# A change to a kernel

A Trainium2 kernel in Tile for eight cores. Each change is traced through the code before it is run; then its result is given, and at the end why.

## The inputs

From the reference program:

~~~python
kernel_name = 'mk_conv_preact_d2_conv_nchw384_25aa02'
def setup_float32(seed: int = 0):
    np.random.seed(seed)
    _w = jnp.asarray
    def _rec_inputs():
        import jax
        import jax.numpy as jnp
        _gk = jax.random.key(0)
        x = -0.0001538 + 1 * jax.random.normal(jax.random.fold_in(_gk, 1), (4, 384, 64, 64), jnp.float32)
        return x
    x = _rec_inputs()
    def _L0_conv_setup():
        import jax, jax.numpy as jnp
        import numpy as np
        DIM = 384
        D_STATE = 16
        D_CONV = 4
        EXPAND = 2
        D_INNER = EXPAND * DIM
        DT_RANK = DIM // 16
        B_SZ, H_SP, W_SP = (4, 64, 64)
        def _silu(v):
            return v * jax.nn.sigmoid(v)
        key = jax.random.key(0)
        ks = jax.random.split(key, 12)
        s = lambda k, shape, scale: jax.random.normal(k, shape, dtype=jnp.float32) * scale
        x = jax.random.normal(ks[0], (B_SZ, DIM, H_SP, W_SP), dtype=jnp.float32)
        inputs = {'x': x, 'ln_w': jnp.ones((DIM,), jnp.float32), 'ln_b': jnp.zeros((DIM,), jnp.float32), 'in_proj_w': s(ks[1], (2 * D_INNER, DIM), DIM ** (-0.5)), 'conv_w': s(ks[2], (D_INNER, 1, D_CONV), D_CONV ** (-0.5)), 'conv_b': s(ks[3], (D_INNER,), 0.02), 'x_proj_w': s(ks[4], (DT_RANK + 2 * D_STATE, D_INNER), D_INNER ** (-0.5)), 'dt_w': s(ks[5], (D_INNER, DT_RANK), DT_RANK ** (-0.5)), 'dt_b': s(ks[6], (D_INNER,), 0.5) - 4.0, 'A_log': jnp.log(jnp.broadcast_to(jnp.arange(1, D_STATE + 1, dtype=jnp.float32), (D_INNER, D_STATE))), 'D': jnp.ones((D_INNER,), jnp.float32), 'out_proj_w': s(ks[7], (DIM, D_INNER), D_INNER ** (-0.5))}
        return inputs
    _L0_conv_all = _L0_conv_setup()
    _L0_conv_in = {k: v for k, v in _L0_conv_all.items() if k in ('ln_w', 'ln_b', 'in_proj_w', 'conv_w', 'conv_b', 'x_proj_w', 'dt_w', 'dt_b', 'A_log', 'D', 'out_proj_w', )}
    del _L0_conv_all
    def _L1_conv_setup():
        import jax, jax.numpy as jnp
        import numpy as np
        K, P, S, HEADS = (3, 1, 2, 12)
        key = jax.random.key(0)
        ks = jax.random.split(key, 6)
        B, C, H, W = (8, 384, 64, 64)
        k4h = K ** 4 * HEADS
        return {'x': jax.random.normal(ks[0], (B, C, H, W), jnp.float32), 'attn_w': jax.random.normal(ks[1], (k4h, C), jnp.float32) * 0.02, 'attn_b': jnp.zeros((k4h,), jnp.float32), 'conv_w': jax.random.normal(ks[2], (K * K * C, C), jnp.float32) * np.sqrt(2.0 / (K * K * C)), 'proj_w': jax.random.normal(ks[3], (C, C), jnp.float32) * 0.02, 'proj_b': jnp.zeros((C,), jnp.float32)}
    _L1_conv_all = _L1_conv_setup()
    _L1_conv_in = {k: v for k, v in _L1_conv_all.items() if k in ('attn_w', 'attn_b', 'conv_w', 'proj_w', 'proj_b', )}
    del _L1_conv_all
    return {
        "x": x,
        "L0_conv_ln_w": _L0_conv_in["ln_w"],
        "L0_conv_ln_b": _L0_conv_in["ln_b"],
        "L0_conv_in_proj_w": _L0_conv_in["in_proj_w"],
        "L0_conv_conv_w": _L0_conv_in["conv_w"],
        "L0_conv_conv_b": _L0_conv_in["conv_b"],
        "L0_conv_x_proj_w": _L0_conv_in["x_proj_w"],
        "L0_conv_dt_w": _L0_conv_in["dt_w"],
        "L0_conv_dt_b": _L0_conv_in["dt_b"],
        "L0_conv_A_log": _L0_conv_in["A_log"],
        "L0_conv_D": _L0_conv_in["D"],
        "L0_conv_out_proj_w": _L0_conv_in["out_proj_w"],
        "L1_conv_attn_w": _L1_conv_in["attn_w"],
        "L1_conv_attn_b": _L1_conv_in["attn_b"],
        "L1_conv_conv_w": _L1_conv_in["conv_w"],
        "L1_conv_proj_w": _L1_conv_in["proj_w"],
        "L1_conv_proj_b": _L1_conv_in["proj_b"],
    }
def setup_inputs():
    return {k: jnp.asarray(v).astype(jnp.bfloat16) for k, v in setup_float32(0).items()}
~~~

## The kernel

This version passes the check below. Parts that the changes do not touch are left out, as marked.

~~~python
import numpy as np
import concourse.bass as bass
from concourse import mybir
from concourse.kernels.custom_comms import collective
BF = mybir.dt.bfloat16
F32 = mybir.dt.float32
ALU = mybir.AluOpType
ACT = mybir.ActivationFunctionType
AX = mybir.AxisListType
ET = mybir.EngineType
T = 512
NCH = 8
NS = 16
HEADS = 12
PAIRS = [[0, 1], [2, 3], [4, 5], [6, 7]]
# ... lines 16 to 27 left out
def kernel(tc, ins, outs):
    nc = tc.nc
    out = outs[0]
    sync = nc.sync
    V, S, G, PE = nc.vector, nc.scalar, nc.gpsimd, nc.tensor
    pid = sync.partition_id()
    hb = pid % 2
    c = np.arange(384)
    gm = (c[:, None] // 12 == c[None, :] // 12).astype(np.float32)
    gmask_d = nc.inline_tensor(gm.reshape(3, 128, 384), name="gmask")
    ident_d = nc.inline_tensor(_bf16(np.eye(128)), name="identc")
    flag = np.zeros((2, 128, 4), np.float32)
    flag[0, :, 0] = 1.0
    flag[1, :, 1] = 1.0
    flag[0, :, 2] = 1.0
    flag[1, :8, 2] = 1.0
    flag_d = nc.inline_tensor(flag, name="flagc")
# ... lines 45 to 50 stand in the diff
    projT_d = nc.dram_tensor("projT_d", [128, 3, 384], BF, kind="Internal")
    im = np.zeros((128, 14), np.float32)
    for i in range(14):
        im[9 * i:9 * i + 9, i] = 1.0
    imask_d = nc.inline_tensor(im, name="imaskc")
    v_d = nc.dram_tensor("v_d", [544, 9, 384], BF, kind="Internal")
    at_d = nc.dram_tensor("at_d", [544, 9, 108], BF, kind="Internal")
    gat_d = [nc.dram_tensor(f"gat{t}_d", [128, 8, 1536], BF, kind="Internal") for t in range(4)]
    X1_d = nc.dram_tensor("x1pad", [384, 68 * 64], BF, kind="Internal")
    with tc.sbuf_pool(name="keep", bufs=1) as keep:
        ident = keep.tile([128, 128], BF, name="ident")
        sync.dma_start(out=ident[:], in_=ident_d[:, :])
        flags = keep.tile([128, 4], F32, name="flags")
        sync.dma_start(out=flags[:], in_=flag_d[bass.ds(hb, 1), :, :].rearrange("a p f -> p (a f)"))
        ones_col = keep.tile([128, 1], BF, name="ones_col")
        V.memset(ones_col[:], 1.0)
# ... lines 67 to 72 left out
        st2 = keep.tile([128, 3, NCH, 6], F32, name="st2")
        def gn_coeffs(pool, psum, mv, tag):
# ... lines 75 to 78 left out
            V.tensor_tensor(sq[:], mv[:, :, 0], mv[:, :, 0], ALU.mult)
            V.tensor_copy(e[:, :, 0], mv[:, :, 0])
            V.tensor_tensor(e[:, :, 1], mv[:, :, 1], sq[:], ALU.add)
            gp = psum.tile([128, 512], F32, name="m")
            for ct in range(3):
                for kt in range(3):
                    PE.matmul(gp[:, 2 * ct:2 * ct + 2], gmask[:, kt, 128 * ct:128 * ct + 128], e[:, kt, :],
                              start=(kt == 0), stop=(kt == 2))
            g = pool.tile([128, 3, 2], F32, name=f"g_{tag}")
            V.tensor_scalar(g[:].rearrange("p a b -> p (a b)"), gp[:, 0:6], 1.0 / 12.0, None, ALU.mult)
            var = pool.tile([128, 3], F32, name=f"var_{tag}")
            V.tensor_tensor(sq[:], g[:, :, 0], g[:, :, 0], ALU.mult)
# ... lines 91 to 93 left out
            S.activation(std[:], var[:], ACT.Sqrt, bias=epsc[:])
            s = pool.tile([128, 3], F32, name=f"s_{tag}")
            V.reciprocal(s[:], std[:])
            b = pool.tile([128, 3], F32, name=f"b_{tag}")
            V.tensor_tensor(b[:], g[:, :, 0], s[:], ALU.mult)
            V.tensor_scalar(b[:], b[:], -1.0, None, ALU.mult)
            return s, b
        with tc.sbuf_pool(name="mw", bufs=1) as mw:
            inT = mw.tile([128, 3, 1152], BF, name="inT")
            wb = mw.tile([128, 9], F32, name="wb")
            xpT = mw.tile([128, 6, 56], BF, name="xpT")
            dtT = mw.tile([24, 384], BF, name="dtT")
            outT = mw.tile([128, 3, 384], BF, name="outT")
            cdiag = mw.tile([128, 6, 4, 128], BF, name="cdiag")
            convb = mw.tile([128, 6], F32, name="convb")
            dtb = mw.tile([128, 3], F32, name="dtb")
            aneg = mw.tile([128, 3, NS], F32, name="aneg")
            ddiag = mw.tile([128, 3, 128], BF, name="ddiag")
# ... lines 112 to 121 stand in the diff
                sync.dma_start(out=lnb[:], in_=ins["L0_conv_ln_b"].rearrange("(t p) -> p t", p=128))
                lnw32 = pw.tile([128, 3], F32, name="lnw32")
                V.tensor_copy(lnw32[:], lnw[:])
                wn = pw.tile([128, 9, 384], BF, name="wn")
                W = ins["L0_conv_in_proj_w"]
                for i, off in enumerate((hb * 384, (1 - hb) * 384, 768 + hb * 384)):
                    sync.dma_start(out=wn[:, 3 * i:3 * i + 3, :],
                                   in_=W[bass.ds(off, 384), :].rearrange("(t p) c -> p t c", p=128))
                xpn = pw.tile([56, 2, 384], BF, name="xpn")
                for i, off in enumerate((hb * 384, (1 - hb) * 384)):
                    sync.dma_start(out=xpn[:, i, :], in_=ins["L0_conv_x_proj_w"][:, bass.ds(off, 384)])
                cwn = pw.tile([128, 6, 4], BF, name="cwn")
                cbn = pw.tile([128, 6], BF, name="cbn")
                for i, off in enumerate((hb * 384, (1 - hb) * 384)):
                    sync.dma_start(out=cwn[:, 3 * i:3 * i + 3, :],
                                   in_=ins["L0_conv_conv_w"][bass.ds(off, 384), 0, :].rearrange("(t p) k -> p t k", p=128))
                    sync.dma_start(out=cbn[:, 3 * i:3 * i + 3],
                                   in_=ins["L0_conv_conv_b"][bass.ds(off, 384)].rearrange("(t p) -> p t", p=128))
                dtn = pw.tile([128, 3, 24], BF, name="dtn")
                sync.dma_start(out=dtn[:], in_=ins["L0_conv_dt_w"].rearrange("(t p) r -> p t r", p=128))
                dtbn = pw.tile([128, 3], BF, name="dtbn")
                sync.dma_start(out=dtbn[:], in_=ins["L0_conv_dt_b"].rearrange("(t p) -> p t", p=128))
                aln = pw.tile([128, 3, NS], BF, name="aln")
                sync.dma_start(out=aln[:], in_=ins["L0_conv_A_log"].rearrange("(t p) n -> p t n", p=128))
                dn = pw.tile([128, 3], BF, name="dn")
                sync.dma_start(out=dn[:], in_=ins["L0_conv_D"].rearrange("(t p) -> p t", p=128))
                on = pw.tile([128, 3, 384], BF, name="on")
                sync.dma_start(out=on[:], in_=ins["L0_conv_out_proj_w"].rearrange("(t p) d -> p t d", p=128))
                g_all = pw.tile([128, 3, 4096], BF, name="g_all")
                for ct in range(3):
                    for q in range(2):
                        sync.dma_start(out=g_all[:, ct, 2048 * q:2048 * q + 2048],
                                       in_=xin[ct, :, 2048 * q:2048 * q + 2048])
                st1 = pw.tile([128, 3, 8, 6], F32, name="st1")
                mv1 = pw.tile([128, 3, 2], F32, name="mv1")
                for ct in range(3):
                    for q in range(8):
                        V.bn_stats(st1[:, ct, q, :], g_all[:, ct, 512 * q:512 * q + 512])
                    V.bn_aggr(mv1[:, ct, :], st1[:, ct, :, :].rearrange("p a b -> p (a b)"))
                s1, b1 = gn_coeffs(pw, pps, mv1, "l0")
                V.tensor_copy(sb1[:, 0:3], s1[:])
                V.tensor_copy(sb1[:, 3:6], b1[:])
                gsq = pw.tile([128, 3, 4096], BF, name="gsq")
                for q in range(4):
                    sl = slice(1024 * q, 1024 * q + 1024)
                    for ct in range(3):
                        V.tensor_scalar(g_all[:, ct, sl], g_all[:, ct, sl], s1[:, ct:ct + 1], b1[:, ct:ct + 1], ALU.mult, ALU.add)
                        if ct == 2:
                            G.tensor_tensor(gsq[:, ct, sl], g_all[:, ct, sl], g_all[:, ct, sl], ALU.mult)
                        else:
                            S.activation(gsq[:, ct, sl], g_all[:, ct, sl], ACT.Square)
                lnp = pps.tile([128, 512], F32, name="m")
                for tb in range(32):
                    sl = slice(128 * tb, 128 * tb + 128)
                    for w, src in ((0, g_all), (1, gsq)):
                        for kt in range(3):
                            PE.matmul(lnp[:, 32 * w + tb:32 * w + tb + 1], src[:, kt, sl], ones_col[:],
                                      start=(kt == 0), stop=(kt == 2))
                mu = pw.tile([128, 64], F32, name="mu")
                V.tensor_scalar(mu[:], lnp[:, 0:64], 1.0 / 384.0, None, ALU.mult)
                mu2 = pw.tile([128, 32], F32, name="mu2")
                V.tensor_tensor(mu2[:], mu[:, 0:32], mu[:, 0:32], ALU.mult)
                V.tensor_tensor(mu2[:], mu[:, 32:64], mu2[:], ALU.subtract)
                V.tensor_scalar(mu2[:], mu2[:], 0.0, None, ALU.max)
                sd = pw.tile([128, 32], F32, name="sd")
                S.activation(sd[:], mu2[:], ACT.Sqrt, bias=epsc[:])
                V.reciprocal(mu2[:], sd[:])
                V.tensor_copy(rstd[:], mu2[:])
                wT = pw.tile([128, 3, 1152], BF, name="wT")
                wS = pw.tile([128, 3, 1152], BF, name="wS")
                for ct in range(3):
                    for a, b in ((0, 5), (5, 9)):
                        tp = pps.tile([128, 1024], BF, name="m")
                        for et in range(a, b):
                            PE.transpose(tp[:, 128 * (et - a):128 * (et - a) + 128], wn[:, et, 128 * ct:128 * ct + 128], ident[:])
                        S.copy(wT[:, ct, 128 * a:128 * b], tp[:, 0:128 * (b - a)])
                    V.tensor_scalar(wS[:, ct, :], wT[:, ct, :], lnw32[:, ct:ct + 1], None, ALU.mult)
                wbp = pps.tile([128, 512], F32, name="m")
                for et in range(9):
                    for ct in range(3):
                        PE.matmul(wbp[:, et:et + 1], wT[:, ct, 128 * et:128 * et + 128], lnb[:, ct:ct + 1],
                                  start=(ct == 0), stop=(ct == 2))
                V.tensor_copy(wb[:], wbp[:, 0:9])
                for e0 in range(0, 1152, 384):
                    cm = pps.tile([128, 512], F32, name="m")
                    for ct in range(3):
                        PE.matmul(cm[:, 0:384], onesm[:], wS[:, ct, e0:e0 + 384], start=(ct == 0), stop=(ct == 2))
                    for ct in range(3):
                        V.scalar_tensor_tensor(inT[:, ct, e0:e0 + 384], cm[:, 0:384], -1.0 / 384.0, wS[:, ct, e0:e0 + 384],
                                               ALU.mult, ALU.add)
                tp = pps.tile([128, 1024], BF, name="m")
                for i in range(6):
                    PE.transpose(tp[:, 64 * i:64 * i + 56], xpn[:, i // 3, 128 * (i % 3):128 * (i % 3) + 128], ident[0:56, 0:56])
                V.tensor_copy(xpT[:], tp[:, 0:384].rearrange("p (a b) -> p a b", b=64)[:, :, 0:56])
                tp = pps.tile([128, 1024], BF, name="m")
                for j in range(3):
                    PE.transpose(tp[0:24, 128 * j:128 * j + 128], dtn[:, j, :], ident[:])
                V.tensor_copy(dtT[:], tp[0:24, 0:384])
                for j in range(3):
                    tp = pps.tile([128, 1024], BF, name="m")
                    for ct in range(3):
                        PE.transpose(tp[:, 128 * ct:128 * ct + 128], on[:, ct, 128 * j:128 * j + 128], ident[:])
                    V.tensor_copy(outT[:, j, :], tp[:, 0:384])
                cw32 = pw.tile([128, 6, 4], F32, name="cw32")
                V.tensor_copy(cw32[:], cwn[:])
                V.tensor_copy(convb[:], cbn[:])
                V.tensor_copy(dtb[:], dtbn[:])
                d32 = pw.tile([128, 3], F32, name="d32")
                V.tensor_copy(d32[:], dn[:])
                for i in range(6):
                    for k in range(4):
                        V.tensor_scalar(cdiag[:, i, k, :], ident[:], cw32[:, i, k:k + 1], None, ALU.mult)
                for j in range(3):
                    V.tensor_scalar(ddiag[:, j, :], ident[:], d32[:, j:j + 1], None, ALU.mult)
                S.activation(aneg[:], aln[:], ACT.Exp)
# ... lines 237 to 448 stand in the diff
            projT = la.tile([128, 3, 384], BF, name="projT")
            attnT = la.tile([128, 3, 972], BF, name="attnT")
            convT = la.tile([128, 3, 9, 384], BF, name="convT")
            xf = la.tile([128, 3, 35, 64], BF, name="xf")
            xn = la.tile([128, 3, 35, 66], BF, name="xn")
            o_all = la.tile([128, 3, 9, 544], BF, name="o_all")
            projb = la.tile([128, 3], BF, name="projb")
            projb32 = la.tile([128, 3], F32, name="projb32")
            ab = la.tile([1, 972], BF, name="abload")
            attnb = la.tile([1, 972], BF, name="attnb")
            pooled = la.tile([128, 3, 17, 32], BF, name="pooled")
            imask = la.tile([128, 14], F32, name="imask")
            G.memset(xn[:], 0.0)
            S.dma_start(out=attnT[:], in_=attnT_d[:, :, :])
            for k in range(9):
                (sync, S)[k % 2].dma_start(out=convT[:, :, k, :], in_=convT_d[k])
            S.dma_start(out=projT[:], in_=projT_d[:, :, :])
            S.dma_start(out=ab[:], in_=ins["L1_conv_attn_b"].rearrange("(o f) -> o f", o=1))
            S.dma_start(out=projb[:], in_=ins["L1_conv_proj_b"].rearrange("(t p) -> p t", p=128))
            S.dma_start(out=imask[:], in_=imask_d[:, :])
# ... lines 469 to 471 left out
            for ct in range(3):
                V.bn_aggr(mv2[:, ct, :], st2[:, ct, :, :].rearrange("p a b -> p (a b)"))
            sync.dma_start(out=xf[:].rearrange("p t r w -> p t (r w)"),
                           in_=X1_d.rearrange("(t p) f -> p t f", p=128)[:, :, bass.ds(hb * 2048, 35 * 64)])
            with tc.psum_pool(name="lps0", bufs=2) as lps0:
                s2, b2 = gn_coeffs(la, lps0, mv2, "l1")
            for r0, r1 in ((0, 9), (9, 35)):
                for ct in range(3):
                    V.tensor_scalar(xn[:, ct, r0:r1, 1:65], xf[:, ct, r0:r1, :], s2[:, ct:ct + 1], b2[:, ct:ct + 1],
                                    ALU.mult, ALU.add)
                if r0 == 0:
                    V.tensor_scalar(xn[:, :, 0, :], xn[:, :, 0, :], flags[:, 1:2], None, ALU.mult)
                a0, a1 = (0, 4) if r0 == 0 else (4, 17)
                for ct in range(3):
                    t1 = lwk.tile([128, 13, 64], BF, name="t1")
                    V.tensor_tensor(t1[:, 0:a1 - a0, :], xn[:, ct, 1 + 2 * a0:1 + 2 * a1:2, 1:65],
                                    xn[:, ct, 2 + 2 * a0:2 + 2 * a1 - 1:2, 1:65], ALU.add)
                    V.tensor_tensor(pooled[:, ct, a0:a1, :], t1[:, 0:a1 - a0, 0:64:2], t1[:, 0:a1 - a0, 1:64:2], ALU.add)
            pf = pooled[:].rearrange("p t r w -> p t (r w)")
            with (
                tc.psum_pool(name="psl", bufs=1) as psl,
                tc.psum_pool(name="psv", bufs=2) as psv,
                tc.psum_pool(name="pso", bufs=2) as pso,
                tc.psum_pool(name="psq", bufs=2) as psq,
                tc.collective(replica_groups=[list(range(8))], shared_outs=[g_[:, :, :] for g_ in gat_d], sems=4) as cc,
            ):
                scale = float(32 ** -0.5)
                def vconv(tl):
                    r0, nr = 4 * tl, (4 if tl < 4 else 1)
                    m = 32 * nr
                    vt = lwk.tile([128, 9, 384], BF, name="vt")
                    for q in range(9):
                        ki, kj = q // 3, q % 3
                        p = psv.tile([128, 512], F32, name="v")
                        for ct in range(3):
                            for r in range(nr):
                                PE.matmul(p[32 * r:32 * r + 32, 0:384], xn[:, ct, 2 * (r0 + r) + ki, kj:kj + 63:2],
                                          convT[:, ct, q, :], start=(ct == 0), stop=(ct == 2),
                                          tile_position=(0, 32 * r), skip_group_check=True)
# ... lines 511 to 538 left out
                    at = lwk.tile([128, 9, 108], BF, name="at")
# ... lines 540 to 555 left out
                def mix(tl, vg, ag):
# ... lines 557 to 563 left out
                    for gg in range(ng):
# ... lines 565 to 572 left out
                        src = op[:, :, 0:9 * np_].rearrange("c t (i p) -> c t p i", p=9)
                        S.copy(o_all[:, :, :, g0:g0 + np_], src)
                def project(rb):
                    fin = lwk.tile([128, 3, 512], BF, name="fin")
                    m0 = 4 * rb
                    for ot in range(3):
                        p = psq.tile([128, 8, 64], F32, name="q")
                        mms = []
                        for ki in (1, 2, 0):
                            for kj in (1, 2, 0):
                                for ct in range(3):
# ... lines 584 to 586 left out
                                    if kj == 1:
                                        dst = p[:, ra:8:2, 0:64:2]
                                    elif kj == 2:
                                        dst = p[:, ra:8:2, 1:64:2]
                                    else:
                                        rhs = rhs[:, :, 1:32]
                                        dst = p[:, ra:8:2, 1:62:2]
# ... lines 594 to 599 left out
                    return cc.remote_dma_broadcast_einops(
                        gat_d[rb].rearrange("p r f -> p r f"), fin[:].rearrange("p t f -> p (t f)"),
                        remote_sem=cc.sems[rb], repeat="R p f -> S p R f")
                def store(rb, inc):
                    cc.wait_inc(cc.sems[rb], inc, acquire=[gat_d[rb][:, :, :]])
                    for b in range(4):
                        for hh in range(2):
                            r0 = 32 * hh + 8 * rb
# ... lines 608 to 614 left out
                for tl in range(5):
# ... lines 616 to 618 left out
                    nxt = regroup(tl + 1) if tl < 4 else None
# ... lines 620 to 626 left out
~~~

## The check

Each version is built for the chip and then run in the instruction-level simulator with its race detector on. The run must end, and the outputs must be finite and agree with the reference within bounds. A version can fail by a data race, a semaphore race, a deadlock, NaN or inf, wrong values, a read of memory that it has not written, or a refusal by the build. The simulator fills memory that was never written with NaN and refuses most reads of bytes that still belong to an earlier tile. Tile gives a tile its slot at its first write; tiles of one tag take their slots in the order in which the code first writes them, while other ready work may be reordered; a deadlock over slots is found when the kernel is built.

## Change 1, to the kernel above

~~~diff
--- before.py
+++ after.py
@@ -45,6 +45,7 @@
     xin = ins["x"][0].rearrange("(t p) h w -> t p (h w)", p=128)
     P_d = [nc.dram_tensor(f"part{k}", [384, T], BF, kind="Internal") for k in range(NCH)]
     R_d = [nc.dram_tensor(f"red{k}", [384, T], BF, kind="Internal") for k in range(NCH)]
+    D_d = [nc.dram_tensor(f"bdiag{h}", [128, 4, 128, 8], BF, kind="Internal") for h in range(2)]
     C_d = [nc.dram_tensor(f"cst{k}", [NS, T], BF, kind="Internal") for k in range(NCH)]
     attnT_d = nc.dram_tensor("attnT_d", [128, 3, 972], BF, kind="Internal")
     convT_d = nc.dram_tensor("convT_d", [9, 128, 3, 384], BF, kind="Internal")
@@ -112,10 +113,12 @@
             fident = mw.tile([128, 128], BF, name="fident")
             sb1 = mw.tile([128, 6], F32, name="sb1")
             rstd = mw.tile([128, 32], BF, name="rstd")
-            maskI = mw.tile([128, 128, 4], BF, name="maskI")
-            V.tensor_copy(maskI[:], ident[:].unsqueeze(2).to_broadcast([128, 128, 4]))
             V.tensor_scalar(fident[:], ident[:], flags[:, 0:1], None, ALU.mult)
             with tc.sbuf_pool(name="pw", bufs=1) as pw, tc.psum_pool(name="pps", bufs=4) as pps:
+                zd = pw.tile([128, 4096], BF, name="zd")
+                G.memset(zd[:], 0.0)
+                for h in range(2):
+                    nc.gpsimd.dma_start(out=D_d[h].rearrange("p a b n -> p (a b n)"), in_=zd[:])
                 lnw = pw.tile([128, 3], BF, name="lnw")
                 sync.dma_start(out=lnw[:], in_=ins["L0_conv_ln_w"].rearrange("(t p) -> p t", p=128))
                 lnb = pw.tile([128, 3], BF, name="lnb")
@@ -237,212 +240,272 @@
                 V.tensor_scalar(aneg[:], aneg[:], -1.0, None, ALU.mult)
             with (
                 tc.sbuf_pool(name="ma", bufs=2) as ma,
-                tc.sbuf_pool(name="ms", bufs=3) as ms,
+                tc.sbuf_pool(name="ms", bufs=1) as ms,
                 tc.psum_pool(name="psb", bufs=3) as psb,
                 tc.psum_pool(name="psy", bufs=1) as psy,
                 tc.psum_pool(name="psm", bufs=2) as psm,
             ):
-                state = {}
+                LA = 11
+                SL = 3 * NS
+                state = [dict() for _ in range(NCH)]
                 hs = [[mw.tile([128, T], BF, name=f"h{j}_{n}") for n in range(NS)] for j in range(3)]
-                xbprev = {}
-                def l1_weights():
+                xbt = mw.tile([128, 6, T + 4], BF, name="xbt")
+                V.memset(xbt[:], 0.0)
+                later = []
+                def weight_pieces():
                     aw = ins["L1_conv_attn_w"].rearrange("(hp q) c -> q hp c", q=9)
                     for q in range(9):
-                        t = ma.tile([128, 384], BF, name="wload")
-                        sync.dma_start(out=t[0:108, :], in_=aw[q])
-                        tp = psm.tile([128, 1024], BF, name="m")
-                        for ct in range(3):
-                            PE.transpose(tp[:, 128 * ct:128 * ct + 108], t[0:108, 128 * ct:128 * ct + 128], ident[0:108, 0:108])
-                        w = ma.tile([128, 3, 128], BF, name="wst")
-                        S.mul(w[:, :, 0:108], tp[:, 0:384].rearrange("p (a b) -> p a b", b=128)[:, :, 0:108], 0.25)
-                        sync.dma_start(out=attnT_d[:, :, 108 * q:108 * q + 108], in_=w[:, :, 0:108])
-                        yield
+                        yield aw[q], 108, attnT_d[:, :, 108 * q:108 * q + 108], 0.25
                     for k in range(9):
                         for ot in range(3):
-                            t = ma.tile([128, 384], BF, name="wload")
                             r0 = 384 * k + 128 * ot
-                            sync.dma_start(out=t[:], in_=ins["L1_conv_conv_w"][r0:r0 + 128, :])
-                            tp = psm.tile([128, 1024], BF, name="m")
-                            for ct in range(3):
-                                PE.transpose(tp[:, 128 * ct:128 * ct + 128], t[:, 128 * ct:128 * ct + 128], ident[:])
-                            w = ma.tile([128, 3, 128], BF, name="wst")
-                            S.copy(w[:].rearrange("p a b -> p (a b)"), tp[:, 0:384])
-                            sync.dma_start(out=convT_d[k, :, :, 128 * ot:128 * ot + 128], in_=w[:])
-                            yield
+                            yield ins["L1_conv_conv_w"][r0:r0 + 128, :], 128, convT_d[k, :, :, 128 * ot:128 * ot + 128], 1.0
                     for ot in range(3):
-                        t = ma.tile([128, 384], BF, name="wload")
-                        sync.dma_start(out=t[:], in_=ins["L1_conv_proj_w"][128 * ot:128 * ot + 128, :])
-                        tp = psm.tile([128, 1024], BF, name="m")
-                        for ct in range(3):
-                            PE.transpose(tp[:, 128 * ct:128 * ct + 128], t[:, 128 * ct:128 * ct + 128], ident[:])
+                        yield (ins["L1_conv_proj_w"][128 * ot:128 * ot + 128, :], 128,
+                               projT_d[:, :, 128 * ot:128 * ot + 128], 1.0)
+                pieces = weight_pieces()
+                def weight_piece():
+                    nxt = next(pieces, None)
+                    if nxt is None:
+                        return
+                    src, rows, dst, scale = nxt
+                    t = ma.tile([128, 384], BF, name="wload")
+                    sync.dma_start(out=t[0:rows, :], in_=src)
+                    tp = psm.tile([128, 1024], BF, name="m")
+                    for ct in range(3):
+                        PE.transpose(tp[:, 128 * ct:128 * ct + rows], t[0:rows, 128 * ct:128 * ct + 128], ident[0:rows, 0:rows])
+                    def evac():
                         w = ma.tile([128, 3, 128], BF, name="wst")
-                        S.copy(w[:].rearrange("p a b -> p (a b)"), tp[:, 0:384])
-                        sync.dma_start(out=projT_d[:, :, 128 * ot:128 * ot + 128], in_=w[:])
-                        yield
-                def phase_a(k):
-                    t0 = T * k
-                    d = {}
-                    state[k] = d
-                    rp = psm.tile([128, 512], F32, name="m")
-                    for tb in range(4):
-                        col = 4 * k + tb
-                        PE.matmul(rp[:, 128 * tb:128 * tb + 128], rstd[:, col:col + 1].to_broadcast([128, 128]), ident[:],
-                                  start=True, stop=True)
-                    rb = ma.tile([128, T], BF, name="rb")
-                    S.copy(rb[:], rp[:])
-                    xo = ma.tile([128, 3, T], BF, name="xo")
-                    sync.dma_start(out=xo[:], in_=xin[:, :, t0:t0 + T].rearrange("t p f -> p t f"))
-                    d["xo"] = xo
-                    xr = ma.tile([128, 3, T], BF, name="xr", bufs=1)
-                    for ct in range(3):
-                        V.tensor_scalar(xr[:, ct, :], xo[:, ct, :], sb1[:, ct:ct + 1], sb1[:, 3 + ct:4 + ct], ALU.mult, ALU.add)
-                    V.tensor_tensor(xr[:], xr[:], rb[:].unsqueeze(1).to_broadcast([128, 3, T]), ALU.mult)
-                    yield
-                    xb = []
-                    for i in range(6):
+                        S.mul(w[:, :, 0:rows], tp[:, 0:384].rearrange("p (a b) -> p a b", b=128)[:, :, 0:rows], scale)
+                        sync.dma_start(out=dst, in_=w[:, :, 0:rows])
+                    later.append(evac)
+                def feed(kc):
+                    d = state[kc]
+                    t0 = T * kc
+                    items = []
+                    def load():
+                        d["xo"] = ma.tile([128, 3, T], BF, name="xo", bufs=3)
+                        sync.dma_start(out=d["xo"][:], in_=xin[:, :, t0:t0 + T].rearrange("t p f -> p t f"))
+                        d["xr"] = ma.tile([128, 3, T], BF, name="xr", bufs=1)
+                        rp = psm.tile([128, 512], F32, name="m")
+                        for tb in range(4):
+                            col = 4 * kc + tb
+                            PE.matmul(rp[:, 128 * tb:128 * tb + 128], rstd[:, col:col + 1].to_broadcast([128, 128]), ident[:],
+                                      start=True, stop=True)
+                        def evac():
+                            d["rb"] = ma.tile([128, T], BF, name="rb", bufs=1)
+                            S.copy(d["rb"][:], rp[:])
+                        later.append(evac)
+                    items.append((0, load))
+                    def norm(ct):
+                        V.tensor_scalar(d["xr"][:, ct, :], d["xo"][:, ct, :], sb1[:, ct:ct + 1], sb1[:, 3 + ct:4 + ct], ALU.mult, ALU.add)
+                        V.tensor_tensor(d["xr"][:, ct, :], d["xr"][:, ct, :], d["rb"][:], ALU.mult)
+                    for ct in range(3):
+                        items.append((3 + ct, lambda ct=ct: norm(ct)))
+                    def tail():
+                        V.tensor_copy(xbt[:, :, 1:4], xbt[:, :, T + 1:T + 4])
+                    items.append((6, tail))
+                    def inp(i):
                         p = psm.tile([128, 512], F32, name="m")
                         for ct in range(3):
-                            PE.matmul(p[:], inT[:, ct, 128 * i:128 * i + 128], xr[:, ct, :], start=(ct == 0), stop=(ct == 2))
-                        xt = ma.tile([128, T], BF, name=f"xb{i}")
-                        S.activation(xt[:], p[:], ACT.Identity, bias=wb[:, i:i + 1])
-                        xb.append(xt)
-                        if i % 2:
-                            yield
-                    xc = []
+                            PE.matmul(p[:], inT[:, ct, 128 * i:128 * i + 128], d["xr"][:, ct, :], start=(ct == 0), stop=(ct == 2))
+                        return p
+                    def inproj(i):
+                        p = inp(i)
+                        later.append(lambda: S.activation(xbt[:, i, 4:T + 4], p[:], ACT.Identity, bias=wb[:, i:i + 1]))
                     for i in range(6):
+                        items.append((7 + i, lambda i=i: inproj(i)))
+                    d["xc"] = [None] * 6
+                    def conv(i):
                         p = psm.tile([128, 512], F32, name="m")
-                        prev = xbprev.get(i)
-                        mms = []
-                        for kk in (3, 2, 1, 0):
-                            s = 3 - kk
-                            mms.append((p[:, s:T], cdiag[:, i, kk, :], xb[i][:, 0:T - s]))
-                            if s and prev is not None:
-                                mms.append((p[:, 0:s], cdiag[:, i, kk, :], prev[:, T - s:T]))
-                        for n_, (o_, l_, r_) in enumerate(mms):
-                            PE.matmul(o_, l_, r_, start=(n_ == 0), stop=(n_ == len(mms) - 1), skip_group_check=True)
-                        xct = ma.tile([128, T], BF, name=f"xc{i}", bufs=2 if i < 3 else 1)
-                        S.activation(xct[:], p[:], ACT.Silu, bias=convb[:, i:i + 1])
-                        xc.append(xct)
+                        for kk in range(4):
+                            PE.matmul(p[:], cdiag[:, i, kk, :], xbt[:, i, 1 + kk:1 + kk + T], start=(kk == 0), stop=(kk == 3))
+                        def evac():
+                            d["xc"][i] = ma.tile([128, T], BF, name=f"xc{i}", bufs=2 if i < 3 else 1)
+                            S.activation(d["xc"][i][:], p[:], ACT.Silu, bias=convb[:, i:i + 1])
+                        later.append(evac)
                     for i in range(6):
-                        xbprev[i] = xb[i]
-                    d["xc"] = xc
-                    d["sz"] = []
+                        items.append((14 + i, lambda i=i: conv(i)))
+                    d["sz"] = [None] * 3
+                    def gate(j):
+                        p = inp(6 + j)
+                        def evac():
+                            d["sz"][j] = ma.tile([128, T], BF, name=f"sz{j}")
+                            S.activation(d["sz"][j][:], p[:], ACT.Silu, bias=wb[:, 6 + j:7 + j])
+                        later.append(evac)
                     for j in range(3):
+                        items.append((20 + j, lambda j=j: gate(j)))
+                    def xproj():
                         p = psm.tile([128, 512], F32, name="m")
-                        for ct in range(3):
-                            PE.matmul(p[:], inT[:, ct, 768 + 128 * j:896 + 128 * j], xr[:, ct, :], start=(ct == 0), stop=(ct == 2))
-                        zt = ma.tile([128, T], BF, name=f"sz{j}")
-                        S.activation(zt[:], p[:], ACT.Silu, bias=wb[:, 6 + j:7 + j])
-                        d["sz"].append(zt)
-                    yield
-                    p = psm.tile([128, 512], F32, name="m")
-                    for i in range(6):
-                        PE.matmul(p[0:56, :], xpT[:, i, :], xc[i][:], start=(i == 0), stop=(i == 5))
-                    xd = ma.tile([56, T], BF, name="xd")
-                    S.copy(xd[:], p[0:56, :])
-                    sync.dma_start(out=C_d[k][:, :], in_=xd[40:56, :])
-                    d["cb"] = []
-                    for h in range(4):
-                        cb = ma.tile([128, 4, T], BF, name="cb", bufs=6)
-                        sync.dma_start(out=cb[:], in_=C_d[k][4 * h:4 * h + 4, :].unsqueeze(0).to_broadcast([128, 4, T]))
-                        d["cb"].append(cb)
-                    bp = psm.tile([128, 1024], BF, name="m")
-                    for tb in range(4):
-                        PE.transpose(bp[:, 64 * tb:64 * tb + 56], xd[:, 128 * tb:128 * tb + 128], ident[0:56, 0:56])
-                    bt = ma.tile([128, 4, NS], BF, name="bt")
-                    V.tensor_copy(bt[:], bp[:, 0:256].rearrange("p (a b) -> p a b", b=64)[:, :, 24:40])
-                    d["D"] = []
-                    for h in range(4):
-                        row = []
+                        for i in range(6):
+                            PE.matmul(p[0:56, :], xpT[:, i, :], d["xc"][i][:], start=(i == 0), stop=(i == 5))
+                        def evac():
+                            xd = ma.tile([56, T], BF, name="xd")
+                            d["xd"] = xd
+                            S.copy(xd[:], p[0:56, :])
+                            sync.dma_start(out=C_d[kc][:, :], in_=xd[40:56, :])
+                        later.append(evac)
+                    items.append((23, xproj))
+                    def btrans():
+                        bp = psm.tile([128, 1024], BF, name="m")
                         for tb in range(4):
-                            dg = ma.tile([128, 128, 4], BF, name=f"dg{tb}", bufs=6)
-                            V.tensor_tensor(dg[:], maskI[:], bt[:, tb, 4 * h:4 * h + 4].unsqueeze(1).to_broadcast([128, 128, 4]), ALU.mult)
-                            row.append(dg)
-                        d["D"].append(row)
-                    yield
-                    d["dt"] = []
-                    us = []
+                            PE.transpose(bp[:, 64 * tb:64 * tb + 56], d["xd"][:, 128 * tb:128 * tb + 128], ident[0:56, 0:56])
+                        def evac():
+                            bt = ma.tile([128, 4, NS], BF, name="bt")
+                            S.copy(bt[:], bp[:, 0:256].rearrange("p (a b) -> p a b", b=64)[:, :, 24:40])
+                            d["cb"], d["D"] = [], []
+                            for h in range(2):
+                                v = D_d[h][:, :, :, :]
+                                diag = bass.AP(tensor=v.tensor, offset=0, ap=[[4104, 128], [1024, 4], [1, 8]])
+                                sync.dma_start(out=diag, in_=bt[:, :, 8 * h:8 * h + 8])
+                                D = ma.tile([128, 4, 128, 8], BF, name="D", bufs=3)
+                                sync.dma_start(out=D[:], in_=v)
+                                d["D"].append(D)
+                                for c2 in (2 * h, 2 * h + 1):
+                                    cb = ma.tile([128, 4, T], BF, name="cb", bufs=5)
+                                    sync.dma_start(out=cb[:], in_=C_d[kc][4 * c2:4 * c2 + 4, :].unsqueeze(0).to_broadcast([128, 4, T]))
+                                    d["cb"].append(cb)
+                        later.append(evac)
+                    items.append((25, btrans))
+                    d["dt"] = [None] * 3
+                    d["u"] = [None] * 3
+                    def delta(j):
+                        p = psm.tile([128, 512], F32, name="m")
+                        PE.matmul(p[:], dtT[:, 128 * j:128 * j + 128], d["xd"][0:24, :], start=True, stop=True)
+                        def evac():
+                            dtt = ma.tile([128, T], BF, name=f"dt{j}")
+                            S.activation(dtt[:], p[:], ACT.Softplus, bias=dtb[:, j:j + 1])
+                            d["dt"][j] = dtt
+                            d["u"][j] = ma.tile([128, T], BF, name=f"u{j}", bufs=1)
+                            G.tensor_tensor(d["u"][j][:], dtt[:], d["xc"][j][:], ALU.mult)
+                        later.append(evac)
                     for j in range(3):
-                        p = psm.tile([128, 512], F32, name="m")
-                        PE.matmul(p[:], dtT[:, 128 * j:128 * j + 128], xd[0:24, :], start=True, stop=True)
-                        dtt = ma.tile([128, T], BF, name=f"dt{j}")
-                        S.activation(dtt[:], p[:], ACT.Softplus, bias=dtb[:, j:j + 1])
-                        d["dt"].append(dtt)
-                        u = ma.tile([128, T], BF, name=f"u{j}", bufs=1)
-                        V.tensor_tensor(u[:], dtt[:], xc[j][:], ALU.mult)
-                        us.append(u)
-                    yield
-                    uT = ma.tile([128, 4, 384], BF, name="uT")
-                    for tb in range(0, 4, 2):
+                        items.append((30 + j // 2, lambda j=j: delta(j)))
+                    def utrans(tb):
+                        if tb == 0:
+                            d["uT"] = ma.tile([128, 4, 384], BF, name="uT")
                         tp = psm.tile([128, 1024], BF, name="m")
                         for a in range(2):
                             for j in range(3):
                                 PE.transpose(tp[:, 384 * a + 128 * j:384 * a + 128 * j + 128],
-                                             us[j][:, 128 * (tb + a):128 * (tb + a) + 128], ident[:])
-                        S.copy(uT[:, tb:tb + 2, :].rearrange("p a b -> p (a b)"), tp[:, 0:768])
-                    d["uT"] = uT
-                    yield
-                def scans(k):
+                                             d["u"][j][:, 128 * (tb + a):128 * (tb + a) + 128], ident[:])
+                        later.append(lambda: S.copy(d["uT"][:, tb:tb + 2, :].rearrange("p a b -> p (a b)"), tp[:, 0:768]))
+                    items.append((37, lambda: utrans(0)))
+                    items.append((38, lambda: utrans(2)))
+                    if kc >= 1:
+                        for s in (27, 34, 40, 42, 44, 46):
+                            items.append((s, weight_piece))
+                    return items
+                def finish(k):
                     d = state[k]
-                    yg, yps = [], []
+                    d["yg"] = [None] * 3
+                    items = []
+                    def gated(j):
+                        d["yg"][j] = ms.tile([128, T], BF, name=f"yg{j}")
+                        V.tensor_tensor(d["yg"][j][:], d["y"][j][:], d["sz"][j][:], ALU.mult)
                     for j in range(3):
-                        yp = psy.tile([128, 512], F32, name=f"y{j}")
-                        PE.matmul(yp[:], ddiag[:, j, :], d["xc"][j][:], start=True, stop=False)
-                        yps.append(yp)
-                    for n in range(NS):
-                        for j in range(3):
-                            a = ms.tile([128, T], F32, name="a", bufs=6)
-                            S.activation(a[:], d["dt"][j][:], ACT.Exp, scale=aneg[:, j, n:n + 1])
-                            bp = psb.tile([128, 512], F32, name="b")
-                            for tb in range(4):
-                                PE.matmul(bp[:, 128 * tb:128 * tb + 128], d["uT"][:, tb, 128 * j:128 * j + 128],
-                                          d["D"][n // 4][tb][:, :, n % 4], start=True, stop=True)
-                            h = hs[j][n]
-                            V.tensor_tensor_scan(h[:], a[:], bp[:], 0.0 if k == 0 else h[:, T - 1:T], ALU.mult, ALU.add)
-                            hc = ms.tile([128, T], BF, name="hc", bufs=4)
-                            G.tensor_tensor(hc[:], h[:], d["cb"][n // 4][:, n % 4, :], ALU.mult)
-                            PE.matmul(yps[j][:], ident[:], hc[:], start=False, stop=(n == NS - 1))
-                            yield
-                    for j in range(3):
-                        g = ms.tile([128, T], BF, name=f"yg{j}", bufs=1)
-                        V.tensor_tensor(g[:], yps[j][:], d["sz"][j][:], ALU.mult)
-                        yg.append(g)
-                    xo = d["xo"]
-                    po = ms.tile([128, 3, T], BF, name="po", bufs=1)
-                    for ct in range(3):
+                        items.append((j, lambda j=j: gated(j)))
+                    def outproj(ct):
+                        if ct == 0:
+                            d["po"] = ms.tile([128, 3, T], BF, name="po")
                         p = psm.tile([128, 512], F32, name="m")
                         for j in range(3):
-                            PE.matmul(p[:], outT[:, j, 128 * ct:128 * ct + 128], yg[j][:], start=(j == 0), stop=False)
-                        PE.matmul(p[:], fident[:], xo[:, ct, :], start=False, stop=True)
-                        S.copy(po[:, ct, :], p[:])
-                    sync.dma_start(out=P_d[k].rearrange("(t p) f -> p t f", p=128), in_=po[:])
-                    collective(tc, "AllReduce", ALU.add, PAIRS, [P_d[k][:, :]], [R_d[k][:, :]])
-                    xs = ms.tile([128, 3, T], BF, name="xs", bufs=1)
-                    sync.dma_start(out=xs[:], in_=R_d[k].rearrange("(t p) f -> p t f", p=128))
-                    for ct in range(3):
-                        V.bn_stats(st2[:, ct, k, :], xs[:, ct, :])
-                    sync.dma_start(out=X1_d[:, 64 + T * k:64 + T * k + T], in_=R_d[k][:, :])
-                    yield
+                            PE.matmul(p[:], outT[:, j, 128 * ct:128 * ct + 128], d["yg"][j][:], start=(j == 0), stop=False)
+                        PE.matmul(p[:], fident[:], d["xo"][:, ct, :], start=False, stop=True)
+                        later.append(lambda: S.copy(d["po"][:, ct, :], p[:]))
+                    for ct in range(3):
+                        items.append((4 + ct, lambda ct=ct: outproj(ct)))
+                    def exchange():
+                        sync.dma_start(out=P_d[k].rearrange("(t p) f -> p t f", p=128), in_=d["po"][:])
+                        collective(tc, "AllReduce", ALU.add, PAIRS, [P_d[k][:, :]], [R_d[k][:, :]])
+                        d["xs"] = ms.tile([128, 3, T], BF, name="xs")
+                        sync.dma_start(out=d["xs"][:], in_=R_d[k].rearrange("(t p) f -> p t f", p=128))
+                        sync.dma_start(out=X1_d[:, 64 + T * k:64 + T * k + T], in_=R_d[k][:, :])
+                    items.append((8, exchange))
+                    def stats(ct):
+                        V.bn_stats(st2[:, ct, k, :], d["xs"][:, ct, :])
+                    for ct in range(3):
+                        items.append((45 + ct, lambda ct=ct: stats(ct)))
+                    return items
+                NG = SL * NCH
+                at_, bt_, hct = {}, {}, {}
+                def loc(g):
+                    s = g % SL
+                    return state[g // SL], g // SL, s // 3, s % 3
+                def emit_exp(g):
+                    d, k, n, j = loc(g)
+                    a = ms.tile([128, T], F32, name="a", bufs=LA + 2)
+                    S.activation(a[:], d["dt"][j][:], ACT.Exp, scale=aneg[:, j, n:n + 1])
+                    at_[g] = a
+                def emit_b(g):
+                    if g >= NG:
+                        return
+                    d, k, n, j = loc(g)
+                    bp = psb.tile([128, 512], F32, name="b")
+                    for tb in range(4):
+                        PE.matmul(bp[:, 128 * tb:128 * tb + 128], d["uT"][:, tb, 128 * j:128 * j + 128],
+                                  d["D"][n // 8][:, tb, :, n % 8], start=True, stop=True)
+                    bt_[g] = bp
+                def emit_scan(g):
+                    d, k, n, j = loc(g)
+                    h = hs[j][n]
+                    V.tensor_tensor_scan(h[:], at_.pop(g)[:], bt_.pop(g)[:], 0.0 if k == 0 else h[:, T - 1:T], ALU.mult, ALU.add)
+                    hc = ms.tile([128, T], BF, name="hc", bufs=4)
+                    G.tensor_tensor(hc[:], h[:], d["cb"][n // 4][:, n % 4, :], ALU.mult)
+                    hct[g] = hc
+                def emit_y(g):
+                    if g < 0:
+                        return
+                    d, k, n, j = loc(g)
+                    if n == 0:
+                        d.setdefault("y", [None] * 3)[j] = psy.tile([128, 512], F32, name=f"y{j}")
+                        PE.matmul(d["y"][j][:], ddiag[:, j, :], d["xc"][j][:], start=True, stop=False)
+                    PE.matmul(d["y"][j][:], ident[:], hct.pop(g)[:], start=False, stop=(n == NS - 1))
+                def flush():
+                    todo = list(later)
+                    later.clear()
+                    for f in todo:
+                        f()
                 zt = keep.tile([128, 3, 192], BF, name="zt")
                 V.memset(zt[:], 0.0)
                 x1v = X1_d.rearrange("(t p) f -> p t f", p=128)
                 sync.dma_start(out=x1v[:, :, 0:64], in_=zt[:, :, 0:64])
                 sync.dma_start(out=x1v[:, :, 65 * 64:68 * 64], in_=zt[:])
-                with tc.manual_schedule(engines={ET.Activation}):
-                    for _ in phase_a(0):
-                        pass
-                    lw = l1_weights()
+                with tc.manual_schedule(engines={ET.Activation, ET.PE, ET.DVE}):
+                    for s, f in feed(0):
+                        f()
+                        flush()
+                    exp_next = 0
+                    while exp_next < LA:
+                        emit_exp(exp_next)
+                        exp_next += 1
+                    emit_b(0)
+                    emit_b(1)
+                    quiet = set(range(15, 24)) | {31, 32}
                     for k in range(NCH):
-                        pa = phase_a(k + 1) if k + 1 < NCH else iter(())
-                        for i, _ in enumerate(scans(k)):
-                            if i % 4 == 3 and i >= 3:
-                                next(pa, None)
-                            if i % 8 == 5 and k >= 1:
-                                next(lw, None)
-                        for _ in pa:
-                            pass
-                    for _ in lw:
-                        pass
+                        items = (finish(k - 1) if k else []) + (feed(k + 1) if k + 1 < NCH else [])
+                        for s in range(SL):
+                            g = SL * k + s
+                            want = min(g + LA, NG - 1)
+                            if s in quiet and k + 1 < NCH:
+                                want = min(want, g)
+                            for _ in range(2):
+                                if exp_next <= want:
+                                    emit_exp(exp_next)
+                                    exp_next += 1
+                            flush()
+                            emit_b(g + 2)
+                            emit_scan(g)
+                            emit_y(g - 2)
+                            for s_, f in items:
+                                if s_ == s:
+                                    f()
+                    emit_y(NG - 2)
+                    emit_y(NG - 1)
+                    flush()
+                    for _, f in sorted(finish(NCH - 1), key=lambda it: it[0]):
+                        f()
+                        flush()
         with (
             tc.sbuf_pool(name="la", bufs=1) as la, tc.sbuf_pool(name="lw", bufs=2) as lwk,
         ):
~~~

### Trace

1. The hunks, in order.
   - `D_d`: two DRAM tensors `[128, 4, 128, 8]`.
   - `mw` loses `maskI`. `pw` gains `zd`, which G zeroes and a gpsimd DMA copies into both `D_d`.
   - `ms` drops to bufs=1. `xbt` `[128, 6, 516]` enters `mw`, replacing `xb{i}`.
   - Phase A becomes `feed` items with evacuations deferred in `later`. `dg` becomes `D` (bufs=3), `cb` has 5 slots and `xo` 3.
   - Scans become `emit_exp`, `emit_b`, `emit_scan` and `emit_y`, with `a` at `LA + 2` = 13 slots. `finish` takes the chunk tail.
   - PE and DVE join Activation in the manual schedule.

2. Diagonal scatter. `D_d` has strides 4096, 1024, 8, 1, so element (p, tb, p, n) lies at 4104p + 1024tb + n, which is `[[4104, 128], [1024, 4], [1, 8]]`. The last element is 4104·127 + 3072 + 7 = 524287, exactly the end. Off-diagonal zeros come from `zd`, 128·4096 elements per tensor. The diagonal positions do not change between chunks, so old values are overwritten. `D[n // 8][:, tb, :, n % 8]` selects the right diagonal. The write, the next `D` read and the following chunk's write share one DRAM tensor; Tile orders tracked accesses, and the AP carries `v.tensor`.

3. Convolution history. Column 4+t holds x[t]. Tap `kk` reads from 1+kk, so kk=0 gives x[t-3] and kk=3 gives x[t]; the last read ends at column 515. The tail copies 513..515 into 1..3 at s=6, before `inproj` at s=7 rewrites 4..515 and after the previous chunk's `conv`. In chunk 0 it copies zeros from the memset. Values agree with the old split matmuls.

4. Can a deferred closure be read too early? `rb` is written at s=1 and read at s=3. `inproj(5)` at s=12 is evacuated at s=13, before `conv(0)` at s=14. `conv(5)` evacuates at s=20, `xproj` runs at s=23, `xd` arrives at s=24 and `btrans` runs at s=25. `delta` runs at s=30, 30, 31 and evacuates at s=31, 32. `utrans` at s=37, 38 evacuates at s=38, 39. The first `emit_b` for the next chunk comes at s=46, after all of these.

5. Exp lookahead. The prologue emits 0..10. In chunk 0, exp_next is 26 after s=14. Quiet steps 15..23 emit nothing, since it already exceeds g. From s=24 two per step give 40 after s=30; s=33..36 reach 48, and s=37 emits exp 48. Its `dt` was evacuated at s=31. At most 12 `a` tiles are live against 13 slots.

6. PSUM. `psb` 3, `psy` 3 and `psm` 2 fill eight banks. `emit_b(g + 2)` precedes `emit_scan(g)`, leaving g, g+1 and g+2 live: three. For `y0`, the last accumulation (local g=45) is emitted at s=47; `gated(0)` reads it at s=0 of the next chunk, and the new `y0` starts at s=2. `y2` ends at s=1, is read at s=2 and restarts at s=4. Two deltas at s=30 take both `m` slots, and s=31 flushes before taking another.

7. Rotation as a cycle question. `cb[3]` of chunk k+1 takes the slot of `cb[2]` of chunk k, whose readers run until s=35, although its load is written at s=26. Does anything before s=35 need that load? Only the next chunk's products on G do, and sync is not manually ordered, so the load waits without blocking. The second `D` takes the slot of `D[0]`, whose last PE read was emitted at s=21. `xo` needs k-1, k and k+1: three slots. `hc` holds three of four. No cycle appears.

8. Weights and tail. Six pieces in each of seven feeds make 42, against 9 + 27 + 3 = 39. `po` is complete at the s=7 flush, before `exchange` at s=8. The stats at s=45..47 read `xs` after its load.

9. Space while `ma` and `ms` are open, in bytes per partition. `ma`: wload 1536, wst 1536, xo 9216, xr 3072, rb 1024, xc0..2 6144, xc3..5 3072, sz 6144, xd 2048, bt 256, D 3·8192 = 24576, cb 5·4096 = 20480, dt 6144, u 3072, uT 6144. Sum 94464. `ms`: a 13·2048 = 26624, hc 4096, yg 3072, po 3072, xs 3072. Sum 39936. Together 134400.

10. Counted the same way, the old pools were `ma` 108800 (xb 12288, dg 24576, cb 24576 included) and `ms` 25600, again 134400. So the change here is neutral, and the growth is in `mw`: plus 6·516·2 = 6192 for `xbt`, minus 1024 for `maskI`, net 5168.

11. `mw`: inT 6912, cdiag 6144, outT 2304, dtT 768, ddiag 768, xpT 672, fident 256, aneg 192 and about 224 of small padded tiles make 18240. `hs` adds 48·1024 = 49152 and `xbt` 6208 padded: 73600. With the 134400 that is 208000.

12. `keep` stays open: zt 1152, st2 576, ident 256, flags and ones_col about 64. `gmask` is used by both `gn_coeffs` calls, so if it is in `keep` it outlives `pw`; its source is fp32, giving 3·384·4 = 4608. `onesm` adds 256 if bf16, and `epsc` 32. With `gmask`, that is about 6944, with the allocations of `gmask`, `onesm` and `epsc` among left-out lines.

13. On that count the total is about 214944. The Trainium skill's SBUF page gives 224 KiB active less a 16 KiB descriptor scratch, about 208 KiB or 212992. The old total on the same count is about 209760, which fits and agrees with the passing version. The new one is over by roughly 1950 bytes. Were `gmask` held as bf16, the total would fall to about 212640 and just fit, but the fp32 inline source speaks against that.

14. Weighing. Indices, order, slots and banks close. The space sum does not: xbt's 6 KiB in `mw` has no matching saving beyond `maskI`. A refusal for space would come at build, ahead of any run. The doubt lies in the left-out `keep` tiles and the exact limit. The forecast is a refusal by the build, with passing the close alternative.

Verdict before the run: the build refuses it (chance of passing: 46 in 100).

### Result

The version passed the check.

## Why change 1 passed

A near version deadlocked:

~~~text
concourse.bass_interp.DeadlockException: Deadlock detected!
Tile xo_1671 (needed by I-1672, InstDMACopy from kernel.py::288) is waiting for a slot of tag 'xo' (without tag= or offset=, a tile's tag is its name) of pool 'ma' (bufs=2); all of that tag's slots are held by xo_694, xo_909.
Tile wload_2365 (needed by I-2366, InstDMACopy from kernel.py::273) is waiting for a slot of tag 'wload' (without tag= or offset=, a tile's tag is its name) of pool 'ma' (bufs=2); all of that tag's slots are held by wload_2159, wload_2269.
[cut]
~~~

From that version to this one:

~~~diff
--- before.py
+++ after.py
@@ -285,5 +285,5 @@
                     items = []
                     def load():
-                        d["xo"] = ma.tile([128, 3, T], BF, name="xo")
+                        d["xo"] = ma.tile([128, 3, T], BF, name="xo", bufs=3)
                         sync.dma_start(out=d["xo"][:], in_=xin[:, :, t0:t0 + T].rearrange("t p f -> p t f"))
                         d["xr"] = ma.tile([128, 3, T], BF, name="xr", bufs=1)
~~~

The place closest to breaking is the `xo` rotation under the new manual order of PE and DVE. For k from 1 to 6, three chunks' `xo` are needed at once. `load` of chunk k+1 runs at s=0, chunk k's tile is kept for its own `finish`, and `outproj` of chunk k-1 still reads `d["xo"][:, ct, :]` at s=4 to 6. The line `ma.tile([128, 3, T], BF, name="xo", bufs=3)` gives each its slot.

With two slots, at k=1 the load of chunk 2 must wait for chunk 0's tile. The cycle follows from the code:
- `norm(0)`, emitted on DVE after `emit_scan` at s=3, waits for that load.
- `emit_scan` at s=4 stands behind `norm(0)`.
- On PE at s=5, `emit_b(g + 2)` writes the `b` tile of local step 7, which needs the slot of step 4 among three, released only by that scan.
- `outproj(1)` and `outproj(2)` stand behind it on PE, so chunk 0's `xo` is never released.

The message fits: xo_1671 waits while xo_694 and xo_909 hold the two slots, and the differing line is the slot count alone. The `wload` entry is likely a follow-on. The deciding rule comes from the code and the message: a slot is freed only after its last reader, and manual order forbids moving that reader forward.

On a chip. No chip run of this version is shown, and a pass in the simulator leaves that open.

The trace in hindsight. The space forecast of steps 12 to 14 went wrong. "its source is fp32, giving 3·384·4 = 4608" counted in `keep` a tile whose allocation is not printed; `gn_coeffs` allocates `gmask` in the `pool` it is passed.

The printed sums of step 11 (208000) plus the `keep` tiles whose allocation is printed (`zt`, `st2`, `ident`, `flags`, `ones_col`) make 210048, which leaves 2944 bytes below the 212992 that the trace set as limit. The refusal therefore rested on what was assumed for left-out tiles, above all on an fp32 `gmask` in `keep`. Step 13 itself computed about 212640 for a bf16 `gmask`, which fits, yet step 14 ranked the refusal first. Step 13 also compared with the SBUF page's "≈208 KiB" to the byte, a doubt that step 14 named but did not weigh enough. The pass shows that the total or the limit was misjudged, not which. Step 3 is also a step early in "`inproj` at s=7 rewrites 4..515": the activations that write `xbt` are deferred in `later` and emitted at the flushes of s=8 to 13, so the order it claims still holds.

Step 7 reached the right place and said "xo needs k-1, k and k+1: three slots", but did not follow what two slots would do. Running `norm(0)`, `emit_b` and `outproj` through s=3 to 5 would have shown this to be the real risk. The second-ranked outcome, a pass, was the right one.

To carry over. When engines are put under a manual schedule, count the slots of each tile prefetched before an older tile's last reader, and follow the queues from the prefetch's first consumer to that reader. Do not let a space forecast of a few KiB turn on a tile whose allocation is not printed.
